# A change to a kernel

A Trainium2 kernel in raw Bass. Each change is traced through the code before it is run; then its result is given, and at the end why.

## The inputs

From the reference program:

~~~python
kernel_name = 'mk_gnn_preln_d2_gnn_r8_3df9b3'
~~~

The reference program's inputs, by name, type and shape:

~~~text
x: float32 [6250, 128]
src: int32 [106250]
dst: int32 [106250]
edge_attr_128: float32 [106250, 128]
L0_gnn_W_l1: float32 [128, 128]
L0_gnn_b_l1: float32 [128]
L0_gnn_W_r1: float32 [128, 128]
L0_gnn_W_l2: float32 [128, 128]
L0_gnn_b_l2: float32 [128]
L0_gnn_W_r2: float32 [128, 128]
L0_gnn_W_l3: float32 [128, 128]
L0_gnn_b_l3: float32 [128]
L0_gnn_W_r3: float32 [128, 128]
L1_gnn_mw1: float32 [256, 128]
L1_gnn_mb1: float32 [128]
L1_gnn_uw1: float32 [256, 128]
L1_gnn_ub1: float32 [128]
L1_gnn_uw2: float32 [128, 128]
L1_gnn_ub2: float32 [128]
~~~

## The kernel

This version passes the check below. Parts that the changes do not touch are left out, as marked.

~~~python
from contextlib import ExitStack
import concourse.bass as bass
from concourse import mybir
F32 = mybir.dt.float32
BF16 = mybir.dt.bfloat16
F16 = mybir.dt.float16
I32 = mybir.dt.int32
U32 = mybir.dt.uint32
ALU = mybir.AluOpType
ACT = mybir.ActivationFunctionType
AX_X = mybir.AxisListType.X
P = 128
N = 6250
D = 128
E = 106250
EPS = 1e-5
NTILE = -(-N // P)
NP = NTILE * P
JC = 4
CH = JC * P
NCH = -(-NTILE // JC)
JL = NTILE - (NCH - 1) * JC
BT = 3
W = 31
NA = NP + W
NK = 4
BODY = BT * NK
HALF = BODY // 2
NT = -(-E // (P * BT)) * BT
NB = NT // BT
FULL = NB // NK
LAST = NB - FULL * NK
EP = NT * P
PAD_DST = 8191
DT = 40
ROUND = 4 * NK
NR = DT * NK // ROUND
TR = (FULL + 1 - DT) // NR
R0 = 4
NSTAGE = NK
NC = DT * BODY
CW = NTILE * W
CS = CW + CW % 2
PIECE = [13, 12, 12, 12]
NPIECE = len(PIECE)
RING = 2
# ... lines 47 to 49 left out
FIRST = [R0 * ROUND // NK, DT, DT, 0]
LAYER_TURNS = [FULL + 1 - f for f in FIRST]
LONE = [LAYER_TURNS[0] - R0 * TR, 0, 0, FULL + 1]
ROUNDS = [R0, NR, NR, 0]
ROUNDS_BEFORE = [sum(ROUNDS[:l]) for l in range(4)]
assert LONE[0] >= DT
BLOCKS_BEFORE = [sum((n - 1) * NK + LAST for n in LAYER_TURNS[:l]) for l in range(5)]
HALVES_BEFORE = [sum(n * 2 for n in LAYER_TURNS[:l]) for l in range(4)]
GROUP = [1, TR, TR, 1]
LAPS = [NK, TR * NK // 2, TR * NK // 2, NK]
assert TR * NK % 2 == 0 and LAPS[1] % 2 == 0
def buffer(l, g, k):
    return (NK * g + k) % LAPS[l]
def fills(l, r, b):
    blocks = [BLOCKS_BEFORE[n + 1] - BLOCKS_BEFORE[n] for n in range(4)]
    earlier = sum(max(0, -(-(blocks[n] - b % LAPS[l]) // LAPS[n])) if b % LAPS[l] < LAPS[n] else 0 for n in range(l))
    return (GROUP[l] * NK // LAPS[l]) * r + (earlier + b // LAPS[l])
def after(eng, sem, value):
    if not isinstance(value, int) or value > 0:
        eng.wait_ge(sem, value)
def turns(eng):
    yield 0, NK
    with eng.Fori(1, FULL) as i:
        yield i, NK
    yield FULL, LAST
def turns_counting(eng):
    yield 0, True
    with eng.Fori(1, DT) as i:
        yield i, True
    with eng.Fori(DT, LONE[0]) as i:
        yield i, False
def rounds(eng, l):
    def turns_of(r, last):
        return [(LONE[l] + TR * r + g, LAST if last and g == TR - 1 else NK) for g in range(TR)]
    yield 0, turns_of(0, False)
    with eng.Fori(1, ROUNDS[l] - 1) as r:
        yield r, turns_of(r, False)
    yield ROUNDS[l] - 1, turns_of(ROUNDS[l] - 1, True)
def group_of(l, r, g, m):
    return (m, 0) if GROUP[l] == 1 else (r, g)
def layer_turns(eng, l):
    if l == 3:
        for i, nk in turns(eng):
            yield i, 0, i, nk
        return
    if l == 0:
        for i, _ in turns_counting(eng):
            yield i, 0, i, NK
    for r, group in rounds(eng, l):
        for g, (m, nk) in enumerate(group):
            yield *group_of(l, r, g, m), m, nk
def staggered(*stages):
    for at in range(NCH + max(lag for lag, _ in stages)):
        for lag, stage in stages:
            if 0 <= at - lag < NCH:
                c = at - lag
                stage(c, c % 2, JC if c < NCH - 1 else JL)
def gnn_kernel(nc, x, src_t, dst_t, dst_first, edge_T, WlT, bl, WrT, mw1, mb1, uw1, ub1, uw2, ub2, out):
    with ExitStack() as ctx:
        def sb(name, shape, dt=F32):
            return ctx.enter_context(nc.sbuf_tensor(name, shape, dt))
        def sem(name):
            return ctx.enter_context(nc.semaphore(name))
        bank = [ctx.enter_context(nc.psum_tensor(f"bank{b}", [P, 512], F32)) for b in range(8)]
        table = [nc.dram_tensor(f"table{l}", [NP, D], F32).ap() for l in range(4)]
        counts = nc.dram_tensor("counts", [DT * NK, P, CS], F16).ap()
# ... lines 116 to 130 left out
        first_row = sb("first_row", [1, NB], I32)
# ... lines 132 to 138 left out
        acc = sb("acc", [P, 2, NA])
        parts = sb("parts", [P, 3, NCH * JC, D], BF16)
# ... lines 141 to 145 left out
        HOT, LOWHOT, STAGE = 2 * BT * CS, 2 * BT * P, NSTAGE * CS
# ... lines 147 to 149 left out
        stage = region[:, HOT + LOWHOT:].bitcast(F16).rearrange("p (k n) -> p k n", k=NSTAGE)
        ring = region[:, 0:RING * ROUND * PIECE[0] * W].bitcast(F16).rearrange("p (q b n) -> p q b n", q=RING, b=ROUND)
        EF, PRE = 2 * HALF * P, 2 * BT * D
# ... lines 153 to 160 left out
        dense_sum = sb("dense_sum", [P, 2, ROUND * W])
# ... lines 162 to 166 left out
        hn = sb("hn", [P, 2, JC, D])
        z = sb("z", [P, 2, CH])
        rows = sb("rows", [P, 2, JC, D])
# ... lines 170 to 177 left out
        PREP_LEFT = 15
# ... lines 179 to 185 left out
        added = sem("added")
# ... lines 187 to 191 left out
        piece_used = sem("piece_used")
        round_hot_ready = sem("round_hot_ready")
        round_copied = sem("round_copied")
        dense_added = sem("dense_added")
# ... lines 196 to 199 left out
        acc_zeroed = sem("acc_zeroed")
        degree_ready = sem("degree_ready")
        out_written = [sem("out_written0"), sem("out_written1")]
        table_in = [[sem(f"table_in{l}_{q}") for q in range(2)] for l in range(4)]
        x_chunk_in = [sem(f"x_chunk_in{c}") for c in range(NCH)]
        x_in = [sem("x_in0"), sem("x_in1")]
        LN = ["stats_ready", "var_ready", "std_ready", "rstd_ready", "y_ready", "hn_ready", "turned", "hT_ready"]
        CONV = ["agg_ready", "z_mm", "z_ready", "turned", "rows_ready", "res_ready"]
        PARTS = ["part0_ready", "part1_ready", "rest_ready", "parts_ready"]
        USED = [LN + PARTS, CONV + PARTS, CONV + PARTS, LN + ["agg_ready", "z_mm", "z_ready", "x1_ready", "turned2", "row_mm", "rows_ready"],
                ["z_mm", "z_ready", "row_mm", "rows_ready"]]
        USED[1] = USED[1] + ["inverse_ready"]
        st = [{n: sem(f"n{k}_{n}") for n in names} for k, names in enumerate(USED)]
        LEFT = ["idx", "gathered", "onehot", "summed", "added"]
        lf = [{n: sem(f"left{l}_{n}") for n in LEFT + (["ef_in", "edge_mm", "pre", "msg"] if l == 3 else [])} for l in range(4)]
        def apart(eng):
            eng.sem_inc(passed, 1)
        def cols(c, n):
            return slice(c * CH, c * CH + n * P)
        def node_rows(t, c, n):
            return t[cols(c, n), :].rearrange("(j p) d -> p j d", p=P)
        def by_tile(b, n):
            return bank[b][:, 0:n * P].rearrange("p (j d) -> p j d", j=n)
        def kept(c, n):
            return acc[:, 1, cols(c, n)].rearrange("p (j d) -> p j d", j=n)
        def count_bank(k, b, w):
            return bank[(2 if k % 2 == 0 else 5) + b][:, 0:w]
        block = ctx.enter_context(nc.Block())
        @block.sync
        def _(sp):
            sp.dma_start(dst_i, dst_t).then_inc(edges_in, 16)
            sp.dma_start(first_i, dst_first.to_broadcast([P, NB])).then_inc(edges_in, 16)
            sp.dma_start(first_row[:, :], dst_first).then_inc(edges_in, 16)
            sp.dma_start(src_sb[:, :], src_t).then_inc(edges_in, 16)
            for c in range(NCH):
                n = JC if c < NCH - 1 else JL
                sp.dma_start(kept(c, n), node_rows(x, c, n)).then_inc(x_chunk_in[c], 16)
            for to, of in [(wl[:, :, :], WlT), (wr[:, :, :], WrT), (mw[:, :, :], mw1.rearrange("(t k) m -> k t m", t=2)),
                           (uw[:, :, :], uw1.rearrange("(t k) m -> k t m", t=2)), (uw2_sb[:, :], uw2),
                           (mb1_all[:, 0, :], mb1.rearrange("(o d) -> o d", o=1).to_broadcast([P, D])),
                           (ub2_all[:, 0, :], ub2.rearrange("(o d) -> o d", o=1).to_broadcast([P, D]))]:
                sp.dma_start(to, of).then_inc(consts_in, 16)
            for k in range(4):
                b = ub1 if k == 3 else bl[k]
                sp.dma_start(bcol[:, k:k + 1], b.rearrange("(d o) -> d o", o=1)).then_inc(consts_in, 16)
            def write_table(l, s, ready, of):
                def stage(c, q, n):
                    sp.wait_ge(s[ready], c + 1)
                    sp.dma_start(node_rows(table[l], c, n), of[:, q, 0:n]).then_inc(table_in[l][q], 16)
                return stage
            staggered((0, write_table(0, st[0], "hn_ready", hn)))
            for l in range(4):
                if l == 0:
                    for i, counting in turns_counting(sp):
                        for k in range(NK if counting else 0):
                            sp.wait_ge(counts_ready, NK * i + k + 1)
                            sp.dma_start(counts[bass.ds(NK * i + k, 1), :, 0:CW].rearrange("o p n -> (o p) n"),
                                         stage[:, k, 0:CW]).then_inc(counts_out[k], 16)
                    for k in range(NK):
                        sp.wait_ge(counts_out[k], 16 * DT)
# ... lines 260 to 268 left out
                else:
                    for i, nk in turns(sp):
                        for q in range(-(-nk * BT // HALF)):
                            w = min(HALF, nk * BT - q * HALF) * P
                            after(sp, edge_mm, NK * (i - 1) + NK // 2 * (q + 1))
                            sp.dma_start(efT[:, q, 0:w], edge_T[:, bass.ds((i * 2 + q) * HALF * P, w)]).then_inc(ef_in[q], 16)
                sp.wait_ge(flag_ready, 1)
                n_left = sp.value_load(left_flag[0:1, 0:1], min_val=0, max_val=EP)
                with sp.If(n_left > 0):
                    s = lf[l]
                    with sp.Fori(0, NT) as t:
                        sp.wait_ge(s["added"], NCH * t + 1)
                        apart(sp)
                        sp.dma_start(idx_left[:, :], src_t[:, bass.ds(t, 1)],
                                     allow_slow_non_contiguous=True).then_inc(s["idx"], 16)
                        if l == 3:
                            sp.dma_start(ef_left, edge_T[:, bass.ds(t * P, P)]).then_inc(s["ef_in"], 16)
                    sp.wait_ge(s["added"], NCH * NT + 1)
                if l < 2:
                    staggered((0, write_table(l + 1, st[l + 1], "rows_ready", rows)))
                elif l == 2:
                    def load_x(c, q, n):
                        after(sp, st[3]["x1_ready"], c - 1)
                        sp.dma_start(xin[:, q, 0:n], node_rows(x, c, n)).then_inc(x_in[q], 16)
                    staggered((9, write_table(3, st[3], "rows_ready", rows)), (0, load_x))
            def write_out(c, q, n):
                sp.wait_ge(st[4]["rows_ready"], c + 1)
                sp.dma_start(node_rows(out, c, n), rows[:, q, 0:n]).then_inc(out_written[q], 16)
            staggered((0, write_out))
            sp.wait_ge(out_written[0], 16 * -(-NCH // 2))
            sp.wait_ge(out_written[1], 16 * (NCH // 2))
        @block.gpsimd
        def _(pool):
            nc.gpsimd.memset(ident[:, :], 0.0).then_inc(const_built, 1)
            nc.gpsimd.memset(ones[:, :], 1.0).then_inc(const_built, 1)
            nc.gpsimd.memset(ones_h[:, :], 1.0)
            nc.gpsimd.memset(eps_col[:, :], EPS).then_inc(const_built, 1)
            nc.gpsimd.iota(iota_i, pattern=[[1, CW]], base=0, channel_multiplier=0).then_inc(const_built, 1)
            pool.wait_ge(const_built, 4)
            nc.gpsimd.affine_select(out=ident[:, :], in_=ident[:, :], compare_op=ALU.not_equal, fill=1.0, base=0,
                                    pattern=[[-1, P]], channel_multiplier=1).then_inc(const_built, 1)
            nc.gpsimd.memset(acc[:, 0, :], 0.0).then_inc(acc_zeroed, 1)
            for l in range(4):
                if l > 0:
                    pool.wait_ge(st[l]["z_mm"], NCH)
                    nc.gpsimd.memset(acc[:, 0, :], 0.0).then_inc(acc_zeroed, 1)
                pool.wait_ge(table_in[l][0], 16 * -(-NCH // 2))
                pool.wait_ge(table_in[l][1], 16 * (NCH // 2))
                for r, g, m, nk in layer_turns(pool, l):
                    for t in range(nk * BT):
                        k = t // BT
                        at = buffer(l, g, k) * BT + t % BT
                        half = buffer(l, g, k) // 2
                        if t % HALF == 0:
                            pool.wait_ge(idx_ready, HALVES_BEFORE[l] + 2 * m + t // HALF + 1)
                        if t % BT == 0:
                            if l == 3:
                                after(pool, pre_ready, NK * (m - 1) + k + 1)
                            elif isinstance(m, int):
                                after(pool, block_summed, BLOCKS_BEFORE[l] + max(0, NK * m + k + 1 - LAPS[l]))
                            else:
                                pool.wait_ge(block_summed, BLOCKS_BEFORE[l] + NK * m + k + 1 - LAPS[l])
                            apart(pool)
                        pool.indirect_dma_start(
                            out=gath[:, at, :], out_offset=None, in_=table[l],
                            in_offset=bass.IndirectOffsetOnAxis(ap=idx[:, half, t % HALF:t % HALF + 1].bitcast(U32), axis=0),
                        ).then_inc(gathered[at], 16)
                pool.wait_ge(flag_ready, 1)
                n_left = pool.value_load(left_flag[0:1, 0:1], min_val=0, max_val=EP)
                with pool.If(n_left > 0):
                    s = lf[l]
                    with pool.Fori(0, NT) as t:
                        pool.wait_ge(s["idx"], 16 * t + 16)
                        apart(pool)
                        pool.indirect_dma_start(
# ... lines 344 to 347 left out
        def _(act):
            act.wait_ge(const_built, 5)
            nc.scalar.copy(iota_h[:, :], iota_i).then_inc(prep_act, 1)
            def indices(l, r, q, g=0):
                for k in (2 * q, 2 * q + 1):
                    for j in range(BT):
                        after(act, gathered[buffer(l, g, k) * BT + j], 16 * fills(l, r, NK * g + k))
                if isinstance(r, int) and r == 0:
                    after(act, idx_ready, HALVES_BEFORE[l])
                turn = FIRST[l] + GROUP[l] * r + g
                nc.scalar.copy(idx[:, buffer(l, g, 2 * q) // 2, :], src_sb[:, bass.ds((turn * 2 + q) * HALF, HALF)]).then_inc(idx_ready, 1)
            def last_turn(l, m):
                return isinstance(m, int) and m == LAYER_TURNS[l] - 1
            def deviation(s):
                def stage(c, q, n):
                    act.wait_ge(s["var_ready"], c + 1)
                    nc.scalar.activation(std[:, q, 0:n], meanvar[:, q, 0:n, 1], ACT.Sqrt, bias=eps_col[:, 0:1]).then_inc(s["std_ready"], 1)
                return stage
            def positive(s):
                def stage(c, q, n):
                    act.wait_ge(s["y_ready"], c + 1)
                    nc.scalar.activation(hn[:, q, 0:n], hn[:, q, 0:n], ACT.Relu).then_inc(s["hn_ready"], 1)
                return stage
            def features(s, turned, b):
                def stage(c, q, n):
                    act.wait_ge(s[turned], c + 1)
                    nc.scalar.copy(hT[:, cols(c, n)], bank[b + q][:, 0:n * P]).then_inc(s["hT_ready"], 1)
                return stage
            def second_part(s, of):
                def stage(c, q, n):
                    act.wait_ge(s["rest_ready"], c + 1)
                    nc.scalar.copy(parts[:, 1, c * JC:c * JC + n, :], of[:, q, 0:n]).then_inc(s["part1_ready"], 1)
                return stage
            def first_part(c, q, n):
                act.wait_ge(st[0]["hn_ready"], c + 1)
                nc.scalar.copy(parts[:, 0, c * JC:c * JC + n, :], hn[:, q, 0:n]).then_inc(st[0]["part0_ready"], 1)
            act.wait_ge(edges_in, 64)
            for q in range(2):
# ... lines 386 to 389 left out
            def drain_round(l, r):
                ordinal = ROUNDS_BEFORE[l] + r
                act.wait_ge(piece_used, NPIECE * (ordinal + 1))
                after(act, dense_added, ROUND * ordinal)
                if l == 0:
                    nc.scalar.copy(dense_sum[:, 1, :], bank[7][:, 0:ROUND * W])
                nc.scalar.copy(dense_sum[:, 0, :], bank[6][:, 0:ROUND * W]).then_inc(round_copied, 1)
            for l in range(4):
                if l == 0:
# ... lines 399 to 439 left out
                elif l < 2:
                    s = st[l + 1]
                    def convolved(c, q, n):
                        act.wait_ge(s["z_mm"], c + 1)
                        to = hT[:, cols(c, n)] if l == 0 else z[:, q, 0:n * P]
                        if l == 1:
                            after(act, s["res_ready"], c - 1)
                        nc.scalar.activation(to, bank[q][:, 0:n * P], ACT.Relu, bias=bcol[:, l:l + 1]).then_inc(s["z_ready"], 1)
                    def by_rows(c, q, n):
                        act.wait_ge(s["turned"], c + 1)
                        after(act, table_in[l + 1][q], 16 * (c // 2))
                        after(act, s["rest_ready"], c - 1)
                        nc.scalar.copy(rows[:, q, 0:n], by_tile(2 + q, n)).then_inc(s["rows_ready"], 1)
                        nc.scalar.copy(parts[:, 0, c * JC:c * JC + n, :], by_tile(2 + q, n)).then_inc(s["part0_ready"], 1)
                    staggered((4, second_part(s, hn)), (2, by_rows), (0, convolved))
                else:
                    s = st[3]
                    def convolved(c, q, n):
                        act.wait_ge(s["z_mm"], c + 1)
                        after(act, s["turned"], c - 1)
                        nc.scalar.activation(z[:, q, 0:n * P], bank[q][:, 0:n * P], ACT.Identity, bias=bcol[:, 2:3]).then_inc(s["z_ready"], 1)
                    staggered((7, features(s, "turned2", 4)), (5, positive(s)), (4, deviation(s)), (0, convolved))
            s = st[4]
            def updated(c, q, n):
                act.wait_ge(s["z_mm"], c + 1)
                after(act, s["row_mm"], c - 1)
                nc.scalar.activation(z[:, q, 0:n * P], bank[q][:, 0:n * P], ACT.Silu, bias=bcol[:, 3:4]).then_inc(s["z_ready"], 1)
            staggered((0, updated))
        @block.tensor
        def _(pe):
            pe.wait_ge(const_built, 5)
            def turn_rows(s, turned, b):
                def stage(c, q, n):
                    pe.wait_ge(s["hn_ready"], c + 1)
                    after(pe, s["hT_ready"], c - 1)
                    for j in range(n):
                        m = nc.tensor.transpose(bank[b + q][:, j * P:(j + 1) * P], hn[:, q, j, :], ident[:, :])
                    m.then_inc(s[turned], 1)
                return stage
            staggered((0, turn_rows(st[0], "turned", 2)))
            pe.wait_ge(st[0]["hT_ready"], NCH)
            pe.wait_ge(prep, PREP_LEFT)
            nc.tensor.matmul(bank[7][:, 0:1], ones[:, :], left_n[:, :], start=True, stop=True).then_inc(left_sum, 1)
# ... lines 483 to 497 left out
            def count_block(o, n):
                pe.wait_ge(pairhot_ready, o + 1)
                after(pe, counts_ready, o - 1)
                for j in range(BT):
                    for b in range(3):
                        w = min(512, CW - b * 512)
                        mm = nc.tensor.matmul(count_bank(n, b, w), lowhot[:, n % 2, j, :], pairhot[:, n % 2, j, b * 512:b * 512 + w],
                                              start=(j == 0), stop=(j == BT - 1))
                mm.then_inc(block_counted, 1)
            def edge_products(i, k):
                done = NK * i + k
                if k % 2 == 0:
                    pe.wait_ge(ef_in[k // 2], 16 * i + 16)
                after(pe, pre_ready, done - 1)
                for j in range(BT):
                    t = (k % 2) * BT + j
                    mm = nc.tensor.matmul(bank[4 + k % 2][:, j * D:(j + 1) * D], efT[:, k // 2, t * P:(t + 1) * P],
                                          mw[:, 1, :], start=True, stop=True)
                mm.then_inc(edge_mm, 1)
            for l in range(4):
                if l == 0:
                    for i, counting in turns_counting(pe):
                        for k in range(NK):
                            sum_block(0, i, 0, i, k, lambda t: gath[:, t, :])
                            if counting:
                                count_block(NK * i + k, k)
                if l < 3:
                    for r, group in rounds(pe, l):
                        blocks = [(*group_of(l, r, g, m), m, k) for g, (m, nk) in enumerate(group) for k in range(nk)]
                        ordinal = ROUNDS_BEFORE[l] + r
                        hi = 0
                        for p, w in enumerate(PIECE):
                            for h in range(w):
                                if hi % 4 == 0 and 0 < hi // 4 <= len(blocks):
                                    sum_block(l, *blocks[hi // 4 - 1], lambda t: gath[:, t, :])
                                if h == 0:
                                    pe.wait_ge(counts_in[p % RING], 16 * (NPIECE // RING * ordinal + p // RING + 1))
                                if hi == 0:
                                    after(pe, round_copied, ordinal)
                                for a in range(3):
                                    mm = nc.tensor.matmul(bank[6][:, 0:ROUND * W].rearrange("p (b n) -> p b n", b=ROUND), parts[:, a, hi, :],
                                                          ring[:, p % RING, :, h * W:(h + 1) * W],
                                                          start=(hi == 0 and a == 0), stop=(hi == NTILE - 1 and a == 2))
# ... lines 541 to 555 left out
                with pe.If(n_left > 0):
                    s = lf[l]
                    with pe.Fori(0, NT) as t:
# ... lines 559 to 564 left out
                        for c in range(NCH):
                            w = min(CH, NP - c * CH)
                            pe.wait_ge(s["onehot"], NCH * t + c + 1)
                            mm = nc.tensor.matmul(bank[4][:, 0:w], gath_left if l < 3 else msg_left, hot_left[:, 0:w],
                                                  start=True, stop=True)
                            if l == 0:
                                mm = nc.tensor.matmul(bank[5][:, 0:w], ones[:, :], hot_left[:, 0:w], start=True, stop=True)
                            mm.then_inc(s["summed"], 1)
                    pe.wait_ge(s["added"], NCH * NT + 1)
                if l == 3:
                    break
                s = st[l + 1]
                def convolve(c, q, n):
                    pe.wait_ge(s["agg_ready"], c + 1)
                    after(pe, s["z_ready"], c - 1)
                    nc.tensor.matmul(bank[q][:, 0:n * P], wl[:, l, :], acc[:, 0, cols(c, n)], start=True, stop=False)
                    nc.tensor.matmul(bank[q][:, 0:n * P], wr[:, l, :], hT[:, cols(c, n)], start=False, stop=True).then_inc(s["z_mm"], 1)
                def turn_features(c, q, n):
                    pe.wait_ge(s["res_ready"] if l == 1 else s["z_ready"], c + 1)
                    after(pe, s["part0_ready"] if l < 2 else s["x1_ready"], c - 1)
                    for j in range(n):
                        of = z[:, q, j * P:(j + 1) * P] if l == 2 else hT[:, c * CH + j * P:c * CH + (j + 1) * P]
                        mm = nc.tensor.transpose(bank[2 + q][:, j * P:(j + 1) * P], of, ident[:, :])
                    mm.then_inc(s["turned"], 1)
                def message_rows(c, q, n):
                    pe.wait_ge(s["hT_ready"], c + 1)
                    after(pe, s["rows_ready"], c - 1)
                    for j in range(n):
                        to = bank[6 + q][:, j * P:(j + 1) * P]
                        mm = nc.tensor.matmul(to, hT[:, c * CH + j * P:c * CH + (j + 1) * P], mw[:, 0, :], start=True, stop=True)
                    mm.then_inc(s["row_mm"], 1)
                if l < 2:
                    staggered((2, turn_features), (0, convolve))
                else:
                    staggered((8, message_rows), (6, turn_rows(s, "turned2", 4)), (2, turn_features), (0, convolve))
                    pe.wait_ge(s["hT_ready"], NCH)
            s = st[4]
            pe.wait_ge(added, BLOCKS_BEFORE[4])
            def update(c, q, n):
                after(pe, s["z_ready"], c - 1)
                nc.tensor.matmul(bank[q][:, 0:n * P], uw[:, 0, :], hT[:, cols(c, n)], start=True, stop=False)
                nc.tensor.matmul(bank[q][:, 0:n * P], uw[:, 1, :], acc[:, 0, cols(c, n)], start=False, stop=True).then_inc(s["z_mm"], 1)
            def update_rows(c, q, n):
                pe.wait_ge(s["z_ready"], c + 1)
                after(pe, s["rows_ready"], c - 1)
                for j in range(n):
                    to = bank[2 + q][:, j * P:(j + 1) * P]
                    nc.tensor.matmul(to, z[:, q, j * P:(j + 1) * P], uw2_sb[:, :], start=True, stop=False)
                    mm = nc.tensor.matmul(to, hT[:, c * CH + j * P:c * CH + (j + 1) * P], ident[:, :], start=False, stop=True)
                mm.then_inc(s["row_mm"], 1)
            staggered((0, update), (1, update_rows))
        @block.vector
        def _(dve):
            dve.wait_ge(const_built, 5)
            nc.vector.tensor_copy(iota_f[:, :], iota_i[:, 0:CH])
            def statistics(s, before):
                def stage(c, q, n):
                    before(c, q, n)
                    of = kept(c, n)
                    for j in range(n):
                        m = nc.vector.bn_stats(stats[:, q, j, :], of[:, j, :])
                    m.then_inc(s["stats_ready"], 1)
                    dve.wait_ge(s["stats_ready"], c + 1)
                    after(dve, s["std_ready"], c - 1)
                    for j in range(n):
                        m = nc.vector.bn_aggr(meanvar[:, q, j, :], stats[:, q, j, :])
                    m.then_inc(s["var_ready"], 1)
                return stage
            def normalise(s, written):
                def stage(c, q, n):
                    of = kept(c, n)
                    dve.wait_ge(s["std_ready"], c + 1)
                    nc.vector.reciprocal(rstd[:, q, 0:n], std[:, q, 0:n]).then_inc(s["rstd_ready"], 1)
                    dve.wait_ge(s["rstd_ready"], c + 1)
                    after(dve, s["turned2"] if written is None else s["turned"], c - 1)
                    if written is not None:
                        after(dve, s["part0_ready"], c - 1)
                        after(dve, written[q], 16 * (c // 2))
                    for j in range(n):
                        m = nc.vector.tensor_scalar(hn[:, q, j, :], of[:, j, :], meanvar[:, q, j, 0:1], rstd[:, q, j:j + 1],
                                                    ALU.subtract, ALU.mult)
                    m.then_inc(s["y_ready"], 1)
                return stage
            def x_loaded(c, q, n):
                dve.wait_ge(x_chunk_in[c], 16)
            def first_rest(s, of, to):
                def stage(c, q, n):
                    dve.wait_ge(s["part0_ready"], c + 1)
                    after(dve, s["parts_ready"], c - 1)
                    after(dve, s["part1_ready"], c - 1)
                    nc.vector.tensor_tensor(to[:, q, 0:n], of[:, q, 0:n], parts[:, 0, c * JC:c * JC + n, :], ALU.subtract).then_inc(s["rest_ready"], 1)
                return stage
            def third_part(s, of):
                def stage(c, q, n):
                    dve.wait_ge(s["part1_ready"], c + 1)
                    nc.vector.tensor_tensor(parts[:, 2, c * JC:c * JC + n, :], of[:, q, 0:n], parts[:, 1, c * JC:c * JC + n, :],
                                            ALU.subtract).then_inc(s["parts_ready"], 1)
                return stage
            staggered((3, first_rest(st[0], hn, rows)), (0, statistics(st[0], x_loaded)), (1, normalise(st[0], table_in[0])),
                      (4, third_part(st[0], rows)))
            dve.wait_ge(edges_in, 64)
            steps = [0]
            def step(ins):
                steps[0] += 1
                ins.then_inc(prep, 1)
                dve.wait_ge(prep, steps[0])
            dst_b = dst_i.rearrange("p (b t) -> p b t", t=BT)
            first_b = first_i.rearrange("p (b o) -> p b o", o=1).to_broadcast([P, NB, BT])
            rel_f = rel[:, :, :].rearrange("p b t -> p (b t)")
            outside = xin[:, :, :, :].rearrange("p q j d -> p (q j d)")[:, 0:NT]
            real = z[:, :, :].rearrange("p q n -> p (q n)")[:, 0:NT]
            step(nc.vector.tensor_tensor(rel[:, :, :], dst_b, first_b, ALU.subtract))
            step(nc.vector.tensor_scalar(outside, rel_f, 0.0, None, ALU.is_lt))
            step(nc.vector.tensor_scalar(real, dst_i, float(N), None, ALU.is_lt))
            step(nc.vector.scalar_tensor_tensor(out=outside, in0=rel_f, scalar=float(W), in1=outside, op0=ALU.is_ge, op1=ALU.add))
            step(nc.vector.tensor_scalar(src_high, src_sb[:, 0:NC], 7, None, ALU.arith_shift_right))
            step(nc.vector.tensor_scalar(src_low, src_sb[:, 0:NC], P - 1, None, ALU.bitwise_and))
            step(nc.vector.tensor_copy(low[:, :], src_low))
            step(nc.vector.scalar_tensor_tensor(out=key[:, :], in0=src_high, scalar=float(W), in1=rel_f[:, 0:NC], op0=ALU.mult, op1=ALU.add))
            step(nc.vector.tensor_scalar(left[:, 0:NC], outside[:, 0:NC], -1.0, 1.0, ALU.mult, ALU.add))
            step(nc.vector.scalar_tensor_tensor(out=key[:, :], in0=key[:, :], scalar=1.0, in1=left[:, 0:NC], op0=ALU.add, op1=ALU.mult))
# ... lines 686 to 693 left out
            dve.wait_ge(flag_ready, 1)
            dve.wait_ge(prep_act, 1)
            iota_w = iota_f[:, 0:W].rearrange("p (o w) -> p o w", o=1).to_broadcast([P, BT, W])
            for l in range(4):
                R = 2 if l == 0 else 1
                if l == 0:
                    nc.vector.memset(acc[:, 1, :], 0.0).then_inc(degree_ready, 1)
                    dve.wait_ge(degree_ready, 1)
                def hot(m, k, turn):
                    first = isinstance(m, int) and m == 0
                    after(dve, block_summed, BLOCKS_BEFORE[l] + (0 if first else NK * (m - 1) + k + 1))
                    b = rel[:, bass.ds(NK * turn + k, 1), :].rearrange("p o t -> p t o").to_broadcast([P, BT, W])
                    nc.vector.tensor_tensor(onehot[:, k], iota_w, b, ALU.is_equal).then_inc(onehot_ready, 1)
                def add(m, k, turn):
                    if k == 0 and isinstance(m, int) and m == 0:
                        dve.wait_ge(acc_zeroed, l + 1)
                    done = BLOCKS_BEFORE[l] + NK * m + k
                    w0 = dve.value_load(first_row[0:1, bass.ds(NK * turn + k, 1)], min_val=0, max_val=N - 1)
                    dve.wait_ge(block_summed, done + 1)
                    after(dve, added, done)
                    to = acc[:, 0:R, bass.ds(w0, W)]
                    nc.vector.tensor_tensor(to, to, bank[k % 2][:, 0:R * W].rearrange("p (r w) -> p r w", r=R), ALU.add).then_inc(added, 1)
                def add_dense(r, b, before):
                    ordinal = ROUND * (ROUNDS_BEFORE[l] + r) + b
                    w0 = dve.value_load(first_row[0:1, bass.ds(ROUND * r + b, 1)], min_val=0, max_val=N - 1)
                    if b == 0:
                        dve.wait_ge(round_copied, ROUNDS_BEFORE[l] + r + 1)
                    if b % 2 == 0:
                        dve.wait_ge(added, before)
                    after(dve, dense_added, ordinal)
                    to = acc[:, 0:R, bass.ds(w0, W)]
                    nc.vector.tensor_tensor(to, to, dense_sum[:, 0:R, b * W:(b + 1) * W], ALU.add).then_inc(dense_added, 1)
                def pair_hot(o, n):
                    after(dve, block_counted, o - 1)
                    for j in range(BT):
                        t = bass.ds(BT * o + j, 1)
                        nc.vector.tensor_scalar(lowhot[:, n % 2, j, :], iota_h[:, 0:P], low[:, t], None, ALU.is_equal)
                        m = nc.vector.tensor_scalar(pairhot[:, n % 2, j, 0:CW], iota_h[:, :], key[:, t], None, ALU.is_equal)
                    m.then_inc(pairhot_ready, 1)
                def add_features(i, k):
                    done = NK * i + k
                    dve.wait_ge(edge_mm, done + 1)
                    for j in range(BT):
                        dve.wait_ge(gathered[BT * k + j], 16 * fills(3, i, k) + 16)
                    after(dve, msg_ready, done - 1)
                    nc.vector.tensor_tensor(pre[:, k % 2], bank[4 + k % 2][:, 0:BT * D],
                                            gath[:, BT * k:BT * (k + 1), :].rearrange("p t d -> p (t d)"), ALU.add).then_inc(pre_ready, 1)
                def hot_round(r):
                    after(dve, piece_used, NPIECE * (r - 1) + 2)
                    iota_r = iota_f[:, 0:W].rearrange("p (o w) -> p o w", o=1).to_broadcast([P, ROUND, W])
                    for j in range(BT):
                        b = rel[:, bass.ds(ROUND * r, ROUND), j:j + 1].to_broadcast([P, ROUND, W])
                        m = nc.vector.tensor_tensor(round_hot[:, j, :].rearrange("p (b w) -> p b w", b=ROUND), iota_r, b, ALU.is_equal)
                    m.then_inc(round_hot_ready, 1)
                if l == 0:
                    for i, counting in turns_counting(dve):
                        for k in range(NK):
                            hot(i, k, i + FIRST[0])
                            if k:
                                add(i, k - 1, i + FIRST[0])
                            if counting:
                                pair_hot(NK * i + k, k)
                        add(i, NK - 1, i + FIRST[0])
                    for k in range(NK):
                        dve.wait_ge(counts_out[k], 16 * DT)
                if l < 3:
                    for r, group in rounds(dve, l):
                        blocks = [(m, k) for m, nk in group for k in range(nk)]
                        if l == 0:
                            hot_round(r)
                        for n, (m, k) in enumerate(blocks):
                            hot(m, k, m + FIRST[l])
                            if n:
                                add(*blocks[n - 1], blocks[n - 1][0] + FIRST[l])
                            if 1 <= n <= ROUND // 2 and not (isinstance(r, int) and r == 0):
                                before = BLOCKS_BEFORE[l] + NK * (LONE[l] + TR * r) + n
                                for b in (2 * n - 2, 2 * n - 1):
                                    add_dense(r - 1, b, before)
                                dve.wait_ge(dense_added, ROUND * (ROUNDS_BEFORE[l] + r - 1) + 2 * n)
                        add(*blocks[-1], blocks[-1][0] + FIRST[l])
                    for b in range(ROUND):
                        add_dense(ROUNDS[l] - 1, b, BLOCKS_BEFORE[l + 1])
                    dve.wait_ge(dense_added, ROUND * (ROUNDS_BEFORE[l] + ROUNDS[l]))
                else:
                    for i, nk in turns(dve):
                        for k in range(nk):
                            hot(i, k, i)
                            add_features(i, k)
                            if k:
                                add(i, k - 1, i)
                        add(i, nk - 1, i)
                n_left = dve.value_load(left_flag[0:1, 0:1], min_val=0, max_val=EP)
                dve.wait_ge(added, BLOCKS_BEFORE[l + 1])
                with dve.If(n_left > 0):
                    s = lf[l]
                    nc.vector.memset(hot_left, 0.0).then_inc(s["added"], 1)
                    with dve.Fori(0, NT) as t:
                        if l == 3:
                            dve.wait_ge(s["edge_mm"], t + 1)
                            dve.wait_ge(s["gathered"], 16 * t + 16)
                            nc.vector.tensor_tensor(pre_left, bank[5][:, 0:D], gath_left, ALU.add).then_inc(s["pre"], 1)
                        for c in range(NCH):
                            w = min(CH, NP - c * CH)
                            dve.wait_ge(s["added"], NCH * t + c + 1)
                            nc.vector.tensor_scalar(hot_left, iota_f[:, :], float(CH * c), left[:, bass.ds(t, 1)],
                                                    ALU.add, ALU.is_equal).then_inc(s["onehot"], 1)
                            dve.wait_ge(s["summed"], NCH * t + c + 1)
                            to = acc[:, 0, c * CH:c * CH + w]
                            m = nc.vector.tensor_tensor(to, to, bank[4][:, 0:w], ALU.add)
                            if l == 0:
                                to = acc[:, 1, c * CH:c * CH + w]
                                m = nc.vector.tensor_tensor(to, to, bank[5][:, 0:w], ALU.add)
                            m.then_inc(s["added"], 1)
                    dve.wait_ge(s["added"], NCH * NT + 1)
                if l == 3:
                    break
                s = st[l + 1]
                def at_least_one(c, q, n):
                    to = acc[:, 1, cols(c, n)]
                    nc.vector.tensor_scalar(to, to, 1.0, None, ALU.max).then_inc(degree_ready, 1)
                def inverse(c, q, n):
                    dve.wait_ge(degree_ready, c + 2)
                    to = acc[:, 1, cols(c, n)]
                    nc.vector.reciprocal(to, to).then_inc(s["inverse_ready"], 1)
                def average(c, q, n):
                    if l == 0:
                        dve.wait_ge(s["inverse_ready"], c + 1)
                    to = acc[:, 0, cols(c, n)]
                    nc.vector.tensor_tensor(to, to, acc[:, 1, cols(c, n)], ALU.mult).then_inc(s["agg_ready"], 1)
                def add_input(c, q, n):
                    dve.wait_ge(s["z_ready"], c + 1)
                    to = hT[:, cols(c, n)]
                    nc.vector.tensor_tensor(to, z[:, q, 0:n * P], to, ALU.add).then_inc(s["res_ready"], 1)
                def residual(c, q, n):
                    dve.wait_ge(s["turned"], c + 1)
                    dve.wait_ge(x_in[q], 16 * (c // 2) + 16)
                    nc.vector.tensor_tensor(kept(c, n), xin[:, q, 0:n], by_tile(2 + q, n), ALU.add).then_inc(s["x1_ready"], 1)
                    dve.wait_ge(s["x1_ready"], c + 1)
                def with_bias(c, q, n):
                    dve.wait_ge(s["row_mm"], c + 1)
                    after(dve, table_in[3][q], 16 * (c // 2))
                    nc.vector.tensor_tensor(rows[:, q, 0:n], by_tile(6 + q, n), mb1_all[:, :, :].to_broadcast([P, n, D]),
                                            ALU.add).then_inc(s["rows_ready"], 1)
                def output_bias(c, q, n):
                    nc.vector.tensor_tensor(kept(c, n), kept(c, n), ub2_all[:, :, :].to_broadcast([P, n, D]), ALU.add).then_inc(s["x1_ready"], 1)
                if l == 0:
                    staggered((7, third_part(s, hn)), (5, first_rest(s, rows, hn)), (2, average), (1, inverse), (0, at_least_one))
                elif l == 1:
                    staggered((5, third_part(s, hn)), (3, first_rest(s, rows, hn)), (1, add_input), (0, average))
                else:
                    staggered((9, with_bias), (5, normalise(s, None)), (3, statistics(s, residual)), (0, average))
                    staggered((0, output_bias))
            s = st[4]
            def result(c, q, n):
                dve.wait_ge(s["row_mm"], c + 1)
                dve.wait_ge(st[3]["x1_ready"], NCH + c + 1)
                after(dve, out_written[q], 16 * (c // 2))
                nc.vector.tensor_tensor(rows[:, q, 0:n], by_tile(2 + q, n), kept(c, n), ALU.add).then_inc(s["rows_ready"], 1)
            staggered((0, result))
def kernel(**inputs):
    import numpy as np
    import concourse.bacc as bacc
    from concourse.bass_utils import run_bass_kernel_spmd
    a = {k: np.asarray(v) for k, v in inputs.items()}
    src = np.concatenate([a["src"], np.zeros((FULL + 1) * BODY * P - E, a["src"].dtype)])
    dst = np.concatenate([a["dst"], np.full(EP - E, PAD_DST, a["dst"].dtype)])
# ... lines 860 to 876 left out
    args = [nc.dram_tensor(f"in_{n}", v.shape, mybir.dt.from_np(v.dtype), kind="ExternalInput").ap() for n, v in arrays.items()]
    out = nc.dram_tensor("out", (NP, D), F32, kind="ExternalOutput").ap()
# ... lines 879 to 882 left out
~~~

## The check

Each version is built for the chip and then run in the instruction-level simulator with its race detector on. The run must end, and the outputs must be finite and agree with the reference within bounds. A version can fail by a data race, a semaphore race, a deadlock, NaN or inf, wrong values, a read of memory that it has not written, or a refusal by the build. The simulator fills memory that was never written with NaN and refuses most reads of bytes that still belong to an earlier tile. The race detector takes semaphore waits and drains, with what follows from them, as order. Queue order serves between TensorE's matmuls and transposes, except in the row-tile case below; on another engine it does not order a compute instruction's write after an earlier compute instruction's read, whatever the distance. It also counts as data races, when nothing orders them, two engines on one PSUM bank and 32-partition quadrant, reads included; two matmuls from different row tiles of one tiling mode into one bank and quadrant; and two Pool instructions in which different Q7 cores both read or both write the same 16 partitions, the cores being counted from each operand's start partition. A wait on an engine's compute instruction covers its earlier compute instructions. Most reads of SBUF or PSUM bytes last written under another tensor's name are refused, padding included.

## Change 1, to the kernel above

~~~diff
--- before.py
+++ after.py
@@ -307,11 +307,33 @@
             pool.wait_ge(const_built, 4)
             nc.gpsimd.affine_select(out=ident[:, :], in_=ident[:, :], compare_op=ALU.not_equal, fill=1.0, base=0,
                                     pattern=[[-1, P]], channel_multiplier=1).then_inc(const_built, 1)
-            nc.gpsimd.memset(acc[:, 0, :], 0.0).then_inc(acc_zeroed, 1)
+            nc.gpsimd.memset(acc[:, 0, :], 0.0).then_inc(acc_zeroed, NCH)
+            def first_rest(s, of, to):
+                def stage(c, q, n):
+                    pool.wait_ge(s["part0_ready"], c + 1)
+                    after(pool, s["parts_ready"], c - 1)
+                    after(pool, s["part1_ready"], c - 1)
+                    nc.gpsimd.tensor_tensor(to[:, q, 0:n], of[:, q, 0:n], parts[:, 0, c * JC:c * JC + n, :], ALU.subtract).then_inc(s["rest_ready"], 1)
+                return stage
+            def third_part(s, of):
+                def stage(c, q, n):
+                    pool.wait_ge(s["part1_ready"], c + 1)
+                    nc.gpsimd.tensor_tensor(parts[:, 2, c * JC:c * JC + n, :], of[:, q, 0:n], parts[:, 1, c * JC:c * JC + n, :],
+                                            ALU.subtract).then_inc(s["parts_ready"], 1)
+                return stage
+            def zero(s):
+                def stage(c, q, n):
+                    pool.wait_ge(s["z_mm"], c + 1)
+                    end = NA if c == NCH - 1 else (c + 1) * CH
+                    nc.gpsimd.memset(acc[:, 0, c * CH:end], 0.0).then_inc(acc_zeroed, 1)
+                return stage
             for l in range(4):
-                if l > 0:
-                    pool.wait_ge(st[l]["z_mm"], NCH)
-                    nc.gpsimd.memset(acc[:, 0, :], 0.0).then_inc(acc_zeroed, 1)
+                if l == 0:
+                    staggered((1, third_part(st[0], rows)), (0, first_rest(st[0], hn, rows)))
+                elif l == 3:
+                    staggered((0, zero(st[3])))
+                else:
+                    staggered((3, third_part(st[l], hn)), (0, zero(st[l])))
                 pool.wait_ge(table_in[l][0], 16 * -(-NCH // 2))
                 pool.wait_ge(table_in[l][1], 16 * (NCH // 2))
                 for r, g, m, nk in layer_turns(pool, l):
@@ -639,6 +661,7 @@
                     after(dve, s["turned2"] if written is None else s["turned"], c - 1)
                     if written is not None:
                         after(dve, s["part0_ready"], c - 1)
+                        after(dve, s["rest_ready"], c - 1)
                         after(dve, written[q], 16 * (c // 2))
                     for j in range(n):
                         m = nc.vector.tensor_scalar(hn[:, q, j, :], of[:, j, :], meanvar[:, q, j, 0:1], rstd[:, q, j:j + 1],
@@ -654,14 +677,7 @@
                     after(dve, s["part1_ready"], c - 1)
                     nc.vector.tensor_tensor(to[:, q, 0:n], of[:, q, 0:n], parts[:, 0, c * JC:c * JC + n, :], ALU.subtract).then_inc(s["rest_ready"], 1)
                 return stage
-            def third_part(s, of):
-                def stage(c, q, n):
-                    dve.wait_ge(s["part1_ready"], c + 1)
-                    nc.vector.tensor_tensor(parts[:, 2, c * JC:c * JC + n, :], of[:, q, 0:n], parts[:, 1, c * JC:c * JC + n, :],
-                                            ALU.subtract).then_inc(s["parts_ready"], 1)
-                return stage
-            staggered((3, first_rest(st[0], hn, rows)), (0, statistics(st[0], x_loaded)), (1, normalise(st[0], table_in[0])),
-                      (4, third_part(st[0], rows)))
+            staggered((1, normalise(st[0], table_in[0])), (0, statistics(st[0], x_loaded)))
             dve.wait_ge(edges_in, 64)
             steps = [0]
             def step(ins):
@@ -706,23 +722,23 @@
                     nc.vector.tensor_tensor(onehot[:, k], iota_w, b, ALU.is_equal).then_inc(onehot_ready, 1)
                 def add(m, k, turn):
                     if k == 0 and isinstance(m, int) and m == 0:
-                        dve.wait_ge(acc_zeroed, l + 1)
+                        dve.wait_ge(acc_zeroed, NCH * (l + 1))
                     done = BLOCKS_BEFORE[l] + NK * m + k
                     w0 = dve.value_load(first_row[0:1, bass.ds(NK * turn + k, 1)], min_val=0, max_val=N - 1)
                     dve.wait_ge(block_summed, done + 1)
                     after(dve, added, done)
                     to = acc[:, 0:R, bass.ds(w0, W)]
                     nc.vector.tensor_tensor(to, to, bank[k % 2][:, 0:R * W].rearrange("p (r w) -> p r w", r=R), ALU.add).then_inc(added, 1)
-                def add_dense(r, b, before):
-                    ordinal = ROUND * (ROUNDS_BEFORE[l] + r) + b
-                    w0 = dve.value_load(first_row[0:1, bass.ds(ROUND * r + b, 1)], min_val=0, max_val=N - 1)
-                    if b == 0:
-                        dve.wait_ge(round_copied, ROUNDS_BEFORE[l] + r + 1)
-                    if b % 2 == 0:
-                        dve.wait_ge(added, before)
-                    after(dve, dense_added, ordinal)
-                    to = acc[:, 0:R, bass.ds(w0, W)]
-                    nc.vector.tensor_tensor(to, to, dense_sum[:, 0:R, b * W:(b + 1) * W], ALU.add).then_inc(dense_added, 1)
+                def add_dense(r, windows, before):
+                    ordinal = ROUND * (ROUNDS_BEFORE[l] + r) + windows[0]
+                    w0 = [dve.value_load(first_row[0:1, bass.ds(ROUND * r + b, 1)], min_val=0, max_val=N - 1) for b in windows]
+                    dve.wait_ge(round_copied, ROUNDS_BEFORE[l] + r + 1)
+                    dve.wait_ge(added, before)
+                    for n, b in enumerate(windows):
+                        after(dve, dense_added, ordinal + n)
+                        to = acc[:, 0:R, bass.ds(w0[n], W)]
+                        nc.vector.tensor_tensor(to, to, dense_sum[:, 0:R, b * W:(b + 1) * W], ALU.add).then_inc(dense_added, 1)
+                    dve.wait_ge(dense_added, ordinal + len(windows))
                 def pair_hot(o, n):
                     after(dve, block_counted, o - 1)
                     for j in range(BT):
@@ -767,13 +783,10 @@
                                 add(*blocks[n - 1], blocks[n - 1][0] + FIRST[l])
                             if 1 <= n <= ROUND // 2 and not (isinstance(r, int) and r == 0):
                                 before = BLOCKS_BEFORE[l] + NK * (LONE[l] + TR * r) + n
-                                for b in (2 * n - 2, 2 * n - 1):
-                                    add_dense(r - 1, b, before)
-                                dve.wait_ge(dense_added, ROUND * (ROUNDS_BEFORE[l] + r - 1) + 2 * n)
+                                add_dense(r - 1, (2 * n - 2, 2 * n - 1), before)
                         add(*blocks[-1], blocks[-1][0] + FIRST[l])
-                    for b in range(ROUND):
-                        add_dense(ROUNDS[l] - 1, b, BLOCKS_BEFORE[l + 1])
-                    dve.wait_ge(dense_added, ROUND * (ROUNDS_BEFORE[l] + ROUNDS[l]))
+                    for h in range(2):
+                        add_dense(ROUNDS[l] - 1, range(ROUND // 2 * h, ROUND // 2 * (h + 1)), BLOCKS_BEFORE[l + 1])
                 else:
                     for i, nk in turns(dve):
                         for k in range(nk):
@@ -837,11 +850,11 @@
                 def output_bias(c, q, n):
                     nc.vector.tensor_tensor(kept(c, n), kept(c, n), ub2_all[:, :, :].to_broadcast([P, n, D]), ALU.add).then_inc(s["x1_ready"], 1)
                 if l == 0:
-                    staggered((7, third_part(s, hn)), (5, first_rest(s, rows, hn)), (2, average), (1, inverse), (0, at_least_one))
+                    staggered((7, first_rest(s, rows, hn)), (2, average), (1, inverse), (0, at_least_one))
                 elif l == 1:
-                    staggered((5, third_part(s, hn)), (3, first_rest(s, rows, hn)), (1, add_input), (0, average))
+                    staggered((5, first_rest(s, rows, hn)), (3, add_input), (0, average))
                 else:
-                    staggered((9, with_bias), (5, normalise(s, None)), (3, statistics(s, residual)), (0, average))
+                    staggered((12, with_bias), (8, normalise(s, None)), (6, statistics(s, residual)), (0, average))
                     staggered((0, output_bias))
             s = st[4]
             def result(c, q, n):
~~~

### Trace

1. Diff, in order.
 - Pool's first `memset` of `acc[:, 0, :]` increments `acc_zeroed` by NCH. NTILE is 49, so NCH is 13 and JL is 1.
 - Pool gains `first_rest`, `third_part` and `zero`. These touch `hn`, `rows`, `parts`, `acc[:, 0]`, `rest_ready`, `parts_ready` and `acc_zeroed`.
 - Pool's layer prologue becomes three `staggered` calls.
 - Vector's `normalise` gains `after(dve, s["rest_ready"], c - 1)`.
 - Vector loses `third_part`. The first pass runs normalise before statistics.
 - `add` waits for `NCH * (l + 1)`.
 - `add_dense` takes a list of windows. Callers pass pairs, then two halves of 8.
 - Lags: layer 0 `first_rest` 5 to 7; layer 1 `first_rest` 3 to 5 and `add_input` 1 to 3; layer 2 goes from 9/5/3 to 12/8/6.

2. `acc_zeroed` counts. The first memset gives 13, and layer 0 waits for 13. Each later layer adds 13 chunk increments: 26, 39, 52, matching `NCH * (l + 1)` at l = 1, 2, 3. Each total needs every chunk, and Pool alone increments. An increment of 13 on a compute instruction is unusual: the Trainium skill's overview gives compute semaphores steps of 1, while printed code nowhere shows a larger compute step. This remains a small build risk.

3. `zero` coverage. Chunk 0 clears 0:512, chunk 11 clears 5632:6144, and chunk 12 clears 6144:NA, with NA = 6272 + 31 = 6303, so the window spill is included. Could it erase data still read? `z_mm` reaches c + 1 only after both convolve matmuls of chunk c, the first of which is the last reader of those columns. `average(c)` precedes them through `agg_ready`. Later averages touch other columns. In layer 3, `st[3]["z_mm"]` plays the same part. No overlap.

4. First pass, buffer `hn`. Chunk 2 rewrites `hn[:, 0]`. Readers of chunk 0 are PE (`turned` ≥ 1), ACT `first_part` (`part0_ready` ≥ 1), the table DMA (16) and now Pool `first_rest(0)`. The new line asks `rest_ready` ≥ 1, which covers Pool. At c = 12 it asks 11, covering chunk 10.

5. First pass, buffer `rows`. Pool `first_rest(2)` rewrites `rows[:, 0]`; its waits are `parts_ready` ≥ 1, covering its own `third_part(0)`, and `part1_ready` ≥ 1, covering ACT's read. Pool's `third_part(c)` reads `rows` after `part1_ready` ≥ c + 1, which follows `rest_ready` ≥ c + 1, so its own write is complete. Pool's warning about separate Q7 cores is met by these semaphore waits. All operands are SBUF, partitions 0 to 127, so PSUM is not involved. FP32 minus BF16 on Pool uses its ordinary fp32 path.

6. Vector order in the first pass: normalise(c - 1), then statistics(c). Does `bn_aggr(c)` overwrite `meanvar[q]` while normalise(c - 2) reads it? Its preceding wait `stats_ready` ≥ c + 1 is on a later Vector instruction, so it covers the earlier read. Does `bn_stats(c)` overwrite what `bn_aggr(c - 2)` reads? The `rstd_ready` wait in normalise(c - 1) covers it. At the tail, reciprocal(12) writes `rstd[:, 0]`; statistics(12) came after normalise(10) and waited. ACT's stagger for this pass is left out, but `deviation(c - 1)` needs only statistics(c - 1), now issued before normalise(c - 1).

7. Layer 0 progress. Vector at trip 7 starts `first_rest(0)`, having issued averages 0 to 4; these wait on nothing from ACT or PE. ACT `by_rows(2)` waits for `rest_ready` ≥ 1, met at trip 7. Vector `first_rest(2)` at trip 9 needs `parts_ready` ≥ 1: Pool `third_part(0)` sits at Pool trip 3 after zero(2), needing `z_mm` 3, which averages 0 to 2 permit. At the end Pool performs third parts 10 to 12 after zero(12). No cycle.

8. Layer 1 progress. ACT `convolved(c)` needs `res_ready` ≥ c - 1, meaning `add_input(c - 2)` at Vector trip c + 1. Before it in that trip stands `first_rest(c - 4)`, needing `by_rows(c - 4)` at ACT trip c - 2. PE `turn_features(c - 2)` also needs `add_input(c - 2)` and precedes `convolve(c)`; that add needs only `z_ready` ≥ c - 1. Chunk 6: convolved(6) needs add_input(4), behind first_rest(2), behind by_rows(2). Each edge points backward.

9. Layer 2 progress.
 - SP `load_x(c)` stands behind `write_table(c - 9)`, needing `with_bias(c - 9)` at Vector trip c + 3. `residual(c)` is at c + 6, later, so c = 9 works: with_bias(0) at trip 12, residual(9) at 15.
 - PE trip p: `message_rows(p - 8)` wants with_bias(p - 10), trip p + 2. `turn_rows(p - 6)` wants normalise(p - 6), also trip p + 2. `turn_features(p - 2)` wants residual(p - 4), trip p + 2.
 - Vector trip p + 1 wants `turn_features(p - 5)`, PE trip p - 3, and deviation(p - 7), ACT trip p - 3. Vector trip p + 2 wants PE work of trip p - 2 or earlier.
 - Normalise stays two trips behind statistics and ahead of it in a trip, so `meanvar` keeps its spacing.

10. `add_dense`. In round r with n = 1 the windows are (0, 1); `ordinal` is 16 times the earlier rounds, the waits are ordinal and ordinal + 1, and the tail wait is ordinal + 2, as before. The tail uses 0..7 and 8..15, with waits to ordinal + 8, then + 16. `added` keeps the same `before`. Overlapping windows stay chained. Up to eight loaded offsets are live at once, a modest register demand.

11. The removed order: `parts[:, 2]` used to be a Vector write, so any wait on a later Vector instruction covered it. PE's `prep` wait no longer does for layer 0. Does PE wait for Pool's last third parts before its dense matmuls? The printed PE round waits only for `counts_in` and `round_copied` ahead of hi = 0. SP's lines feeding `counts_in`, 260 to 268, are left out. At l = 1 the passing version must order `third_part(12)` before PE's round through those unseen lines, as no printed PE wait does. Whether that is a `parts_ready` wait is not visible, and likewise at l = 0.

12. The same link protects later `hn` reuse: Vector `first_rest` in layer 1 and normalise in layer 2 rewrite `hn` after Pool's last reads. `acc_zeroed` covers only up to zero(12), issued before the last three third parts. Through a `parts_ready` wait leading to PE and `block_summed`, Vector would be ordered. No printed line contradicts this.

13. Weighing. Printed counts, buffers and staggers close. Residual doubts are the unseen consumer of `parts_ready` (a data race if it is absent), then the 13-step increment. The riskiest printed access is Vector's rewrite of `hn` beside Pool's `first_rest`, closed by `after(dve, s["rest_ready"], c - 1)`. The forecast is a pass.

Verdict before the run: it passes the check (chance of passing: 70 in 100).

### Result

The version failed with a data race.

~~~text
RaceCondition: Single-core race (core 0)
READ(parts) without proper synchronization with prior op WRITE(parts) which is Pool instruction #38, but this READ is only synchronized with Pool instructions through #37.
Prior Instruction I-722 :  PL TensorTensor wait:S[n0_part1_ready]>=13 out=[dt.bfloat16@parts_set+19456:[[19968, 128], [1, 128]]] in=[dt.float32@rows_set:[[1024, 128], [1, 128]], dt.bfloat16@parts_set+12800:[[19968, 128], [1, 128]]] op=AluOpType.subtract  update:S[n0_parts_ready]++1
Current Instruction I-4748 :  PE Matmult out=[dt.float32@bank6_set:[[512, 128], [1, 496]]] in=[dt.float16@region_set+6789:[[15968, 128], [403, 16], [1, 31]], dt.bfloat16@parts_set+19456:[[19968, 128], [1, 128]]] start_tensor_calc=False stop_tensor_calc=True tile_size=(128, 128) tile_position=(0, 0)  update:S[piece_used]++1
~~~

## Trying a fix

Step 11 found it: Pool instruction #38 is `third_part(12)`, the PE's `I-4748` reads its output at `parts_set+19456`, and the PE is ordered only through #37. Each layer's dense rounds must wait for `NCH` of `parts_ready`, which also covers step 12's reuse.

~~~diff
--- before.py
+++ after.py
@@ -545,4 +545,5 @@
                                 count_block(NK * i + k, k)
                 if l < 3:
+                    pe.wait_ge(st[l]["parts_ready"], NCH)
                     for r, group in rounds(pe, l):
                         blocks = [(*group_of(l, r, g, m), m, k) for g, (m, nk) in enumerate(group) for k in range(nk)]
~~~

`parts_ready` of each `st[l]` ends at exactly `NCH`, so the new wait covers all third parts before the first dense matmul of layers 0, 1 and 2. Pool issues them before its gathers and needs no dense round for them, so no cycle appears. Later `hn` and `rows` writes follow through `block_summed`. The remaining risk is a second race in the left-out lines that Vector's old `third_part` order had covered. Chance of passing: 87 in 100.

The patched version passed the check.

The run confirms the missing wait and finds no further fault; the patched version was not run on a chip. The patch cures the fault. The message showed it in layer 0 alone, so the need in layers 1 and 2 was not tested separately. The claim that later `hn` and `rows` writes follow through `block_summed` rests on `sum_block`, whose definition is left out. The wait gives up a possible overlap: chunk 12's third part is first read at hi = 48, so a wait per chunk before the matmuls with a = 2 would also serve.

## Why change 1 failed

The deciding rule is the check's: a wait on an engine's compute instruction covers that engine's earlier compute instructions, not a later one. In the passing kernel `third_part(12)` preceded the `step` instructions on Vector, so `pe.wait_ge(prep, PREP_LEFT)` covered it in layer 0.

Whether a chip would be harmed is unclear: nothing printed guarantees the order, yet in layer 0 many turns separate the two accesses.

The trace in hindsight. Step 11 reached the place and then let it go. It said of the removed Vector order that "PE's `prep` wait no longer does for layer 0", then left the answer to a `parts_ready` wait that might stand in unseen SP lines. The unseen lines were unchanged, and the passing kernel needed no such wait in layer 0. The diff moves the producer and adds no consumer wait on PE. That printed evidence favoured a race.

Step 11 also claimed that at l = 1 "no printed PE wait does" order the write, and inferred a hidden wait from it. That inference was unsound, since any wait on a later Vector instruction would serve, and the definition of `sum_block`, with any waits in it, is left out.

Step 12 built on the same assumed `parts_ready` wait to protect `hn`. In the patched version the new wait supplies that link at PE. Step 13 then kept the unseen consumer as a residual doubt, named the rewrite of `hn` as the riskiest printed access, and forecast a pass. Step 2's doubt about the 13-step increment did not stop the build.

To carry over. When a producer moves to another engine, list every reader that relied on a wait for a later instruction of the old engine, such as `prep` here. Each must be ordered, directly or through other waits, after the moved instruction that wrote what it reads. A wait on that instruction, or on a later compute instruction of the new engine, gives this order; a wait on an earlier one does not.
